# Decoder block: multi-query attention, two-layer LSTM with attention, routed feed-forward

A Trainium2 kernel in raw Bass, and a series of changes to it. Each change is traced through the code, then its result is given.

The kernel runs in phases, each with its own SBUF and PSUM tensors. The attention phase takes 64 pairs of batch rows through a software pipeline: PE, ACT and DVE each run `step(i, u)` for i from -3 to 64, with steps 2 to 59 in a `Fori` loop. In one step PE transposes the normalized input of pair i + 2 into `psK`, computes scores of pair i + 1 in `psSc`, transposes `pr` of pair i through `psT`, and turns the `pv` result of pair i - 1 back to token rows. ACT copies PSUM results to SBUF, while DVE does the max, the subtraction, the reciprocals, the products and the residual add. Counting semaphores, each compared with a threshold linear in i, order all accesses between the engines, including accesses to one PSUM bank.

## The inputs

The reference program's inputs, by name, type and shape:

~~~text
x: float32 [128, 64, 128]
ctx_1024: float32 [128, 64, 128]
L0_attn_Wq: float32 [128, 128]
L0_attn_Wk: float32 [8, 128]
L0_attn_Wv: float32 [8, 128]
L0_xattn_Wi0: float32 [512, 256]
L0_xattn_Wh0: float32 [512, 128]
L0_xattn_bi0: float32 [512]
L0_xattn_bh0: float32 [512]
L0_xattn_Wi1: float32 [512, 128]
L0_xattn_Wh1: float32 [512, 128]
L0_xattn_bi1: float32 [512]
L0_xattn_bh1: float32 [512]
L0_xattn_Wq: float32 [128, 128]
L0_xattn_Wo: float32 [128, 256]
L0_xattn_bo: float32 [128]
L0_ffn_router_W: float32 [128, 8]
L0_ffn_router_b: float32 [8]
L0_ffn_W1: float32 [8, 128, 512]
L0_ffn_b1: float32 [8, 512]
L0_ffn_W2: float32 [8, 512, 128]
L0_ffn_b2: float32 [8, 128]
~~~

## The kernel

This version passes the check below. Parts that the changes do not touch are left out, as marked.

~~~python
from contextlib import ExitStack
import concourse.bass as bass
from concourse import mybir
F32 = mybir.dt.float32
F16 = mybir.dt.float16
BF16 = mybir.dt.bfloat16
I32 = mybir.dt.int32
U32 = mybir.dt.uint32
ALU = mybir.AluOpType
ACT = mybir.ActivationFunctionType
AX = mybir.AxisListType
P = 128
B, T, D = 128, 64, 128
NPAIR = B // 2
NH, DK = 16, 8
HG = 4
EPS = 1e-5
GB = B // 2
GP = GB // 2
NE, FF = 8, 512
FC = FF // P
WIDE = 512 // GP
PAD = (WIDE - 4) // 2
NSPLIT = 24
S = 4096.0
NT = B * T // P + NE
WX0, WA0, WH0, WI1, WH1 = 0, 4, 8, 12, 16
def wait(eng, semaphore, value):
    if not (isinstance(value, int) and value <= 0):
        eng.wait_ge(semaphore, value)
def decoder_kernel(nc, x, ctxT, wqT, wkT, wvT, wi0T, wh0T, bi0, bh0, wi1T, wh1T, bi1, bh1,
                   xwq, woT, bo, rw, rb, w1, b1, w2, b2, out):
    x1_dram = nc.dram_tensor("x1_scratch", [B, T, D], F32, kind="Internal").ap()
    xs_dram = nc.dram_tensor("sorted_x", [NT * P, D], F32, kind="Internal").ap()
    ys_dram = nc.dram_tensor("sorted_y", [NT * P, D], F32, kind="Internal").ap()
    with ExitStack() as persist:
        block_sems = []
        def sem(name):
            block_sems.append(nc.alloc_semaphore(name=name))
            return block_sems[-1]
        def clear_semaphores():
            nc.clear_and_free_semaphores(block_sems)
            nc.all_engine_barrier()
            block_sems.clear()
        def sbp(name, shape, dt=F32):
            return persist.enter_context(nc.sbuf_tensor(name, shape, dt))
# ... lines 47 to 49 left out
        X = sbp("X", [P, NPAIR * D])
        Xp = X[:, :].rearrange("p (n d) -> p n d", d=D)
        XA = X[:, :].rearrange("p (t b) -> p t b", b=B)
        s_const = sem("s_const")
        recurrence_ctx = ExitStack()
        def sbr(name, shape, dt=F32):
            return recurrence_ctx.enter_context(nc.sbuf_tensor(name, shape, dt))
        KH = sbr("KH", [P, 2, B * T], F16)
        VH = sbr("VH", [P, 2, NPAIR, D], F16)
        XT = sbr("XT", [P, 2, T, B], F16)
        WL = sbr("WL", [P, 20, 2, P], F16)
        WO2 = sbr("WO2", [P, 2, P], F16)
        BL = sbr("BL", [P, 2, 4 * P], BF16)
        onesb = sbr("onesb", [P, GB], BF16)
        II = sbr("II", [P, 64])
# ... lines 65 to 73 left out
        with ExitStack() as c1:
            def sb(name, shape, dt=F32):
                return c1.enter_context(nc.sbuf_tensor(name, shape, dt))
            def ps(name, shape, dt=F32):
                return c1.enter_context(nc.psum_tensor(name, shape, dt))
            CT = XT[:, :, :, :].rearrange("p a t b -> p (a t b)").bitcast(F32)
# ... lines 80 to 116 left out
            with nc.Block() as block:
# ... lines 118 to 155 left out
                def _(pool):
                    pool.memset(bb[:, :, :], 0.0).then_inc(s_bz, 1)
                    pool.memset(ident[:, :], 0.0).then_inc(s_const, 1)
                    pool.memset(ones[:, :], 1.0).then_inc(s_const, 1)
                    pool.memset(II[:, :], 0.0).then_inc(s_const, 1)
# ... lines 161 to 173 left out
                def _(pe):
                    pe.wait_ge(s_const, 9)
                    pe.wait_ge(v_mx, 8)
                    nc.tensor.transpose(psS[0:8, 0:P], mx[:, :], ident[:, :]).then_inc(p_sc, 1)
                    pe.wait_ge(v_sc, 2)
                    nc.tensor.matmul(psS[:, 128:136], ones[0:8, :], dg[:, :], start=True, stop=True).then_inc(p_sc, 1)
# ... lines 180 to 193 left out
                def _(dve):
# ... lines 195 to 204 left out
                    for k, w in enumerate((wq_sb, wk_sb, wv_sb)):
                        nc.vector.tensor_reduce(mx[:, 5 + k:6 + k], w[:, :], AX.X, ALU.max,
                                                apply_absolute_value=True).then_inc(v_mx, 1)
                    dve.wait_ge(s_ctx, 16)
                    nc.vector.tensor_reduce(mx[:, 4:5], CT, AX.X, ALU.max,
                                            apply_absolute_value=True).then_inc(v_mx, 1)
                    dve.wait_ge(p_sc, 1)
                    nc.vector.tensor_reduce(mxr[:, :], psS[0:8, 0:P], AX.X, ALU.max).then_inc(v_sc, 1)
                    dve.wait_ge(v_sc, 1)
                    nc.vector.tensor_scalar(dg[:, :], ident[0:8, 0:8], mxr[:, 0:1], None, ALU.mult).then_inc(v_sc, 1)
                    dve.wait_ge(p_sc, 2)
                    n = 2
                    def step(ins):
                        nonlocal n
                        n += 1
                        ins.then_inc(v_sc, 1)
                        dve.wait_ge(v_sc, n)
                    step(nc.vector.tensor_scalar(gm[:, :], psS[:, 128:136], 1e-12, 1e12, ALU.max, ALU.min))
                    step(nc.vector.tensor_scalar(pw[:, :].bitcast(I32), gm[:, :].bitcast(I32), 0x7F800000, None,
                                                 ALU.bitwise_and))
                    step(nc.vector.tensor_scalar(tmp[:, 0:2], pw[:, 0:2], 2.0 ** -13, None, ALU.mult))
                    step(nc.vector.scalar_tensor_tensor(tmp[:, 2:3], pw[:, 4:5], 2.0 ** -6, pw[:, 2:3],
                                                        ALU.mult, ALU.mult))
                    step(nc.vector.tensor_scalar(tmp[:, 4:5], pw[:, 4:5], 2.0 ** -8, 2.0 ** -6, ALU.max, ALU.mult))
                    step(nc.vector.tensor_tensor(tmp[:, 3:4], tmp[:, 4:5], pw[:, 3:4], ALU.mult))
                    step(nc.vector.reciprocal(sc[:, 0:4], tmp[:, 0:4]))
# ... lines 231 to 233 left out
                    dve.wait_ge(s_const, 9)
                    nc.vector.tensor_reduce(pm[:, :], ident[:, :].rearrange("p (h k) -> p h k", h=2), AX.X,
                                            ALU.add).then_inc(v_pm, 1)
                    dve.wait_ge(v_pm, 1)
                    nc.vector.tensor_scalar(
                        smask[:, :].rearrange("p (n h k) -> p n h k", h=2, k=2),
                        pm[:, :].unsqueeze(1).unsqueeze(3).broadcast_to([P, GP, 2, 2]),
                        sc[:, IK:IK + 1], None, ALU.mult).then_inc(v_b, 1)
                    nc.vector.tensor_reduce(par[:, 0:1], ident[0:64, 0:64:2], AX.X, ALU.add).then_inc(v_b, 1)
                    nc.vector.tensor_reduce(par[:, 1:2], ident[0:64, 1:64:2], AX.X, ALU.add).then_inc(v_b, 1)
                    dve.wait_ge(v_b, 3)
                    nc.vector.tensor_scalar(pmask[:, :, :], par[:, :].unsqueeze(2).broadcast_to([64, 2, 64]),
# ... lines 246 to 249 left out
                    def step2(ins):
                        nonlocal n2
                        n2 += 1
                        ins.then_inc(v_b, 1)
                        dve.wait_ge(v_b, n2)
# ... lines 255 to 286 left out
        with ExitStack() as c2:
            def sb(name, shape, dt=F32):
                return c2.enter_context(nc.sbuf_tensor(name, shape, dt))
            def ps(name, shape, dt=F32):
                return c2.enter_context(nc.psum_tensor(name, shape, dt))
            QA = 4
            DOWN = 2.0 ** -18
            wrep = sb("wrep", [P, QA + 1, HG, 4, DK])
            wst = sb("wst", [P, 2, QA + 1, P], F16)
            wvs = sb("wvs", [P, 2, DK], F16)
            m4 = sb("m4", [P, 4])
            lo = sb("lo", [P, 2])
            s2 = sb("s2", [P, 8])
            pmv = sb("pmv", [P, 2])
            ob = sb("ob", [P, 2, 2, DK])
            st6 = sb("st6", [P, NPAIR, 6])
            mv = sb("mv", [P, NPAIR, 2])
# ... lines 304 to 309 left out
            QS = sb("QS", [P, 2, 512], F16)
            KS = sb("KS", [P, 2, P], F16)
            VB = sb("VB", [P, 2, 2, 2, DK])
            pmx = sb("pmx", [P, 2, NH])
            pr = sb("pr", [P, 2, NH, 64])
            prT = sb("prT", [P, 8, P])
            pv = sb("pv", [P, 512])
            rden = sb("rden", [P, NH])
            yv = sb("yv", [P, NH, DK])
            psSc = ps("psSc", [P, 4, 512])
            psQ = ps("psQ", [P, 512])
            psK = ps("psK", [P, 512])
            psT = ps("psT", [P, 2, 512])
            v_c = sem("v_c")
            v_s2 = sem("v_s2")
# ... lines 325 to 335 left out
            v_qs = sem("v_qs")
            v_vb = sem("v_vb")
            p_s = sem("p_s")
            v_m = sem("v_m")
            v_sub = sem("v_sub")
            a_ex = sem("a_ex")
# ... lines 342 to 344 left out
            a_o = sem("a_o")
            p_ot = sem("p_ot")
            v_rd = sem("v_rd")
            v_y = sem("v_y")
            v_x1 = sem("v_x1")
            def has(n):
                return not isinstance(n, int) or 0 <= n < NPAIR
            def run_steps(eng, step):
                for i in range(-3, 2):
                    step(i, i % 2)
                with eng.Fori(2, NPAIR - 5, 2) as i:
                    step(i, 0)
                    step(i + 1, 1)
                for i in range(NPAIR - 4, NPAIR + 1):
                    step(i, i % 2)
            with nc.Block() as block:
                @block.tensor
                def _(pe):
                    pe.wait_ge(v_c, 5)
                    pe.wait_ge(v_w2, QA + 2)
                    def split3(out, w, x, first=0):
                        for k, (a, b) in enumerate(((0, 0), (1, 0), (0, 1))):
                            mm = nc.tensor.matmul(out, w(a), x(b), start=(k == 0), stop=(k == 2))
                        return mm
                    def scores(n, u):
                        for a in range(QA):
                            for b in range(2):
                                for g in range(4):
                                    mm = nc.tensor.matmul(
                                        psSc[64 * b:64 * b + 64, g, 64 * a:64 * a + 64],
                                        QS[32 * g:32 * g + 32, u, a * P + 64 * b:a * P + 64 * b + 64],
                                        KS[32 * g:32 * g + 32, u, 64 * b:64 * b + 64],
                                        start=True, stop=True)
                        return mm
                    def step(i, u):
                        if has(i + 2):
                            n = i + 2
                            pe.wait_ge(v_xn, n + 1)
                            wait(pe, v_qs, n)
                            wait(pe, v_vb, n - 1)
                            nc.tensor.transpose(psK[:, 0:P], xn[:, u, :], ident[:, :]).then_inc(p_xt, 1)
                        if has(i + 1):
                            n = i + 1
                            pe.wait_ge(v_qs, n + 1)
                            wait(pe, v_sub, n)
                            scores(n, 1 - u).then_inc(p_s, 1)
                        if has(i - 1):
                            n = i - 1
                            pe.wait_ge(a_o, n + 1)
                            for k in range(4):
                                mm = nc.tensor.transpose(psT[:, 1, k * P:(k + 1) * P], pv[:, k * P:(k + 1) * P], ident[:, :])
                            mm.then_inc(p_ot, 1)
                        if has(i):
                            pe.wait_ge(a_ex, i + 1)
                            for hp in range(8):
                                if hp == 4:
                                    wait(pe, v_y, 2 * i)
                                mm = nc.tensor.transpose(psT[:, hp // 4, (hp % 4) * P:(hp % 4 + 1) * P],
                                                         pr[:, u, 2 * hp:2 * hp + 2, :].rearrange("p h k -> p (h k)"),
                                                         ident[:, :])
                                if hp % 4 == 3:
                                    mm.then_inc(p_pt, 1)
                        if has(i + 2):
                            n = i + 2
                            pe.wait_ge(a_xh, n + 1)
                            pe.wait_ge(v_xl, n + 1)
                            for a in range(QA):
                                split3(psQ[:, a * P:(a + 1) * P], lambda k: wst[:, k, a, :], lambda k: xh[:, u, k, :])
                            mm = split3(psK[:, P:2 * P], lambda k: wst[:, k, QA, :], lambda k: xh[:, u, k, :])
                        if has(i + 1):
                            for b in range(2):
                                for h in range(2):
                                    mm = split3(psK[64 * h:64 * h + 64, 2 * P + DK * b:2 * P + DK * (b + 1)],
                                                lambda k: xh[:, 1 - u, k, 64 * b:64 * b + 64], lambda k: wvs[:, k, :])
                        if has(i + 2) or has(i + 1):
                            mm.then_inc(p_q, 1)
                        if has(i):
                            pe.wait_ge(v_vb, i + 1)
                            for half in range(2):
                                pe.wait_ge(a_pt, 2 * i + half + 1)
                                for w, c0 in ((VB[:, u, :, :, :], 0), (ob[:, :, :, :], 256)):
                                    for j in range(4):
                                        mm = nc.tensor.matmul(psT[32 * j:32 * j + 32, 0, c0 + half * P:c0 + (half + 1) * P],
                                                              w.rearrange("p a b d -> p (a b d)"), prT[:, 4 * half + j, :],
                                                              start=True, stop=True)
                            mm.then_inc(p_o, 1)
                    run_steps(pe, step)
                @block.scalar
                def _(act):
                    act.wait_ge(v_st, 2 * NPAIR + 1)
                    nc.scalar.activation(sd[:, :], sd[:, :], ACT.Sqrt).then_inc(a_sd, 1)
                    act.wait_ge(v_s2, 6)
                    act.wait_ge(v_c, 5)
                    for a in range(QA + 1):
                        nc.scalar.activation(wst[:, 0, a, :], wrep[:, a, :, :, :].rearrange("p g r d -> p (g r d)"), ACT.Copy,
                                             scale=s2[:, a // QA:a // QA + 1]).then_inc(a_w2, 1)
                    nc.scalar.activation(wvs[:, 0, :], wv_sb[:, :], ACT.Copy, scale=s2[:, 2:3]).then_inc(a_w2, 1)
                    def step(i, u):
                        if has(i - 1):
                            n = i - 1
                            act.wait_ge(p_o, n + 1)
                            wait(act, p_ot, n)
                            nc.scalar.activation(pv[:, :], psT[:, 0, :], ACT.Copy).then_inc(a_o, 1)
                        if has(i + 2):
                            n = i + 2
                            act.wait_ge(p_xt, n + 1)
                            nc.scalar.activation(xh[:, u, 0, :], psK[:, 0:P], ACT.Copy, scale=S).then_inc(a_xh, 1)
                        if has(i):
                            wait(act, p_o, i)
                            for k in range(2):
                                act.wait_ge(p_pt, 2 * i + k + 1)
                                nc.scalar.activation(prT[:, 4 * k:4 * k + 4, :].rearrange("p n t -> p (n t)"),
                                                     psT[:, k, :], ACT.Copy).then_inc(a_pt, 1)
                        if has(i + 2):
                            n = i + 2
                            act.wait_ge(p_q, n + 1)
                            wait(act, v_qs, n)
                            nc.scalar.activation(hq[:, :], psQ[:, :], ACT.Copy, scale=lo[:, 0:1]).then_inc(a_hq, 1)
                            nc.scalar.activation(hk[:, :], psK[:, P:2 * P], ACT.Copy, scale=lo[:, 1:2]).then_inc(a_hq, 1)
                        if has(i + 1):
                            act.wait_ge(v_sub, i + 2)
                            pn = pr[:, 1 - u, :, :].rearrange("p h k -> p (h k)")
# ... lines 467 to 469 left out
                def _(dve):
                    nc.vector.tensor_copy(
                        wrep[:, 0:QA, :, :, :].rearrange("p a g r d -> p (a g) r d"),
                        wq_sb[:, :].rearrange("p (h d) -> p h d", d=DK).unsqueeze(2).broadcast_to([P, NH, 4, DK])).then_inc(v_c, 1)
                    nc.vector.tensor_copy(
                        wrep[:, QA, :, :, :].rearrange("p g r d -> p (g r) d"),
                        wk_sb[:, :].unsqueeze(1).broadcast_to([P, 16, DK])).then_inc(v_c, 1)
                    nc.vector.tensor_reduce(m4[:, :], ident[:, :].rearrange("p (g r d) -> p r g d", g=4, r=4),
                                            AX.XY, ALU.add).then_inc(v_c, 1)
                    for b in range(2):
                        nc.vector.tensor_copy(ob[:, b, :, :], pm[:, :].unsqueeze(2).broadcast_to([P, 2, DK])).then_inc(v_c, 1)
                    dve.wait_ge(v_c, 5)
                    nc.vector.tensor_scalar(s2[:, 5:8], pw[:, 5:8], 2.0 ** -13, None, ALU.mult).then_inc(v_s2, 1)
                    dve.wait_ge(v_s2, 1)
                    nc.vector.reciprocal(s2[:, 0:3], s2[:, 5:8]).then_inc(v_s2, 1)
                    nc.vector.scalar_tensor_tensor(s2[:, 3:4], pw[:, 5:6], 2.0 ** -14 * DK ** -0.5, pw[:, 6:7],
                                                   ALU.mult, ALU.mult).then_inc(v_s2, 1)
                    nc.vector.tensor_scalar(s2[:, 4:5], pw[:, 7:8], 2.0 ** -13 / S, None, ALU.mult).then_inc(v_s2, 1)
# ... lines 488 to 491 left out
                    dve.wait_ge(v_c, 7)
                    nc.vector.tensor_scalar(lo[:, :], lo[:, :], DOWN, None, ALU.mult).then_inc(v_s2, 1)
                    for n in range(NPAIR):
                        nc.vector.bn_stats(st6[:, n, :], Xp[:, n, :]).then_inc(v_st, 1)
                    for n in range(NPAIR):
                        dve.wait_ge(v_st, n + 1)
                        nc.vector.bn_aggr(mv[:, n, :], st6[:, n, :]).then_inc(v_st, 1)
                    dve.wait_ge(v_st, 2 * NPAIR)
                    nc.vector.tensor_scalar(sd[:, :], mv[:, :, 1], EPS, None, ALU.add).then_inc(v_st, 1)
                    for a in range(QA + 1):
                        dve.wait_ge(a_w2, a + 1)
                        nc.vector.scalar_tensor_tensor(wst[:, 1, a, :], wrep[:, a, :, :, :].rearrange("p g r d -> p (g r d)"),
                                                       s2[:, a // QA:a // QA + 1], wst[:, 0, a, :],
                                                       ALU.mult, ALU.subtract).then_inc(v_w2, 1)
                    dve.wait_ge(a_w2, QA + 2)
                    nc.vector.scalar_tensor_tensor(wvs[:, 1, :], wv_sb[:, :], s2[:, 2:3], wvs[:, 0, :],
                                                   ALU.mult, ALU.subtract).then_inc(v_w2, 1)
                    dve.wait_ge(a_sd, 1)
                    nc.vector.reciprocal(rs[:, :], sd[:, :]).then_inc(v_rs, 1)
                    dve.wait_ge(v_rs, 1)
                    dve.wait_ge(v_s2, 6)
                    mvf = mv[:, :, :].rearrange("p n k -> p (n k)")
                    def step(i, u):
                        if has(i + 2):
                            n = i + 2
                            dve.wait_ge(a_xh, n + 1)
                            nc.vector.scalar_tensor_tensor(xh[:, u, 1, :], psK[:, 0:P], S, xh[:, u, 0, :],
                                                           ALU.mult, ALU.subtract).then_inc(v_xl, 1)
                        if has(i + 3):
                            n = i + 3
                            wait(dve, p_xt, n - 1)
                            nc.vector.tensor_scalar(xn[:, 1 - u, :], X[:, bass.ds(n * D, D)], mvf[:, bass.ds(n * 2, 1)],
                                                    rs[:, bass.ds(n, 1)], ALU.subtract, ALU.mult).then_inc(v_xn, 1)
                        if has(i - 1):
                            n = i - 1
                            dve.wait_ge(p_ot, n + 1)
                            for b in range(2):
                                q = slice(64 * b, 64 * b + 64)
                                nc.vector.reciprocal(
                                    rden[q, :].rearrange("p (k h) -> p k h", h=2),
                                    psT[q, 1, 256:512].rearrange("p (k b h d) -> p k b h d", b=2, h=2, d=DK)[:, :, b, :, 0]
                                ).then_inc(v_rd, 1)
                            dve.wait_ge(v_rd, 2 * n + 2)
                            for b in range(2):
                                q = slice(64 * b, 64 * b + 64)
                                nc.vector.tensor_tensor(
                                    yv[q, :, :].rearrange("p (k h) d -> p k h d", h=2),
                                    psT[q, 1, 0:256].rearrange("p (k b h d) -> p k b h d", b=2, h=2, d=DK)[:, :, b, :, :],
                                    rden[q, :].rearrange("p (k h) -> p k h", h=2).unsqueeze(3).broadcast_to([64, 8, 2, DK]),
                                    ALU.mult).then_inc(v_y, 1)
                        if has(i + 1):
                            n = i + 1
                            dve.wait_ge(p_s, n + 1)
                            sv = psSc[:, :, 0:256].rearrange("p g (a k) -> p g a k", a=QA)
                            mxv = pmx[:, 1 - u, :].rearrange("p (g a) -> p g a", g=4)
                            nc.vector.tensor_reduce(mxv, sv, AX.X, ALU.max).then_inc(v_m, 1)
                        if has(i + 1):
                            n = i + 1
                            dve.wait_ge(v_m, n + 1)
                            wait(dve, p_pt, 2 * (n - 1))
                            nc.vector.tensor_tensor(pr[:, 1 - u, :, :].rearrange("p (g a) k -> p g a k", g=4), sv,
                                                    mxv.unsqueeze(3).broadcast_to([P, 4, QA, 64]),
                                                    ALU.subtract).then_inc(v_sub, 1)
                        if has(i - 1):
                            n = i - 1
                            dve.wait_ge(v_y, 2 * n + 2)
                            xrow = X[:, bass.ds(n * D, D)].rearrange("p (a g d) -> p a g d", a=QA, g=4)
                            nc.vector.tensor_tensor(xrow, xrow, yv[:, :, :].rearrange("p (g a) d -> p a g d", g=4),
                                                    ALU.add).then_inc(v_x1, 1)
                        if has(i + 2):
                            n = i + 2
                            dve.wait_ge(a_hq, 2 * n + 2)
                            nc.vector.scalar_tensor_tensor(KS[:, u, :], psK[:, P:2 * P], DOWN, hk[:, :],
                                                           ALU.mult, ALU.subtract)
                            nc.vector.scalar_tensor_tensor(QS[:, u, :], psQ[:, :], DOWN, hq[:, :],
                                                           ALU.mult, ALU.subtract).then_inc(v_qs, 1)
                        if has(i + 1):
                            n = i + 1
                            dve.wait_ge(p_q, n + 2)
                            wait(dve, p_o, n - 1)
                            nc.vector.tensor_tensor(
                                VB[:, 1 - u, :, :, :],
                                psK[:, 256:272].rearrange("p (b d) -> p b d", b=2).unsqueeze(2).broadcast_to([P, 2, 2, DK]),
                                pmv[:, :].unsqueeze(1).unsqueeze(3).broadcast_to([P, 2, 2, DK]),
                                ALU.mult).then_inc(v_vb, 1)
                    run_steps(dve, step)
        clear_semaphores()
        with ExitStack() as c3:
            def sb(name, shape, dt=F32):
                return c3.enter_context(nc.sbuf_tensor(name, shape, dt))
# ... lines 582 to 586 left out
            psX = c3.enter_context(nc.psum_tensor("psX", [P, 2, 512], F32))
# ... lines 588 to 597 left out
            with nc.Block() as block:
                @block.sync
                def _(sync):
                    sync.dma_start(x1_dram.rearrange("(n two) t d -> (two t) n d", two=2), Xp).then_inc(s_x1, 16)
                    sync.wait_ge(s_x1, 16)
                @block.tensor
                def _(pe):
                    for c in range(NC4):
                        if c >= 2:
                            pe.wait_ge(v_xt, c - 1)
                        for n in range(4):
                            pe.wait_ge(v_xn, 4 * c + n + 1)
                            mm = nc.tensor.transpose(psX[:, c % 2, n * P:(n + 1) * P], xn[:, (4 * c + n) % 8, :], ident[:, :])
                        mm.then_inc(p_xt, 1)
                def parts(part, c):
                    return XT[:, part, :, 8 * c:8 * c + 8].rearrange("p t b -> p b t")
                @block.scalar
                def _(act):
                    act.wait_ge(v_st3z, 1)
                    nc.scalar.activation(sd[:, :], sd[:, :], ACT.Sqrt).then_inc(a_sd, 1)
                    for c in range(NC4):
                        act.wait_ge(p_xt, c + 1)
                        nc.scalar.activation(parts(0, c), psX[:, c % 2, :].rearrange("p (b t) -> p b t", t=T),
                                             ACT.Copy, scale=S).then_inc(a_xt, 1)
# ... lines 622 to 647 left out
        with ExitStack() as c4:
            def sb(name, shape, dt=F32):
                return c4.enter_context(nc.sbuf_tensor(name, shape, dt))
            class Group:
                pass
            G = []
            for g in range(2):
# ... lines 655 to 675 left out
                ps = lambda n: c4.enter_context(nc.psum_tensor(f"{n}_{t}", [P, 512], F32))
# ... lines 677 to 711 left out
            def run_halves(half, eng):
                half(G[0], None, 0, None)
                half(G[1], G[0], 0, 0)
                half(G[0], G[1], 1, 0)
                with eng.Fori(1, T - 1) as t:
                    half(G[1], G[0], t, t)
                    half(G[0], G[1], t + 1, t)
                half(G[1], G[0], T - 1, T - 1)
                half(None, G[1], None, T - 1)
            with nc.Block() as block:
                @block.sync
                def _(sync):
                    sync.wait_ge(v_zt, 1)
                    for k in range(NT // 8):
                        sync.dma_start(xs_dram[k * 8 * P:(k + 1) * 8 * P, :].rearrange("(p j) d -> p (j d)", j=8),
                                       zt[:, :]).then_inc(d_z, 16)
                    sync.wait_ge(d_z, 16 * (NT // 8))
                @block.tensor
                def _(pe):
                    pe.wait_ge(s_zero, 18)
                    def gates(q, layer, blk, mov, parts=((0, 0), (1, 0), (0, 1))):
                        for j in range(4):
                            for w, m in parts:
                                mm = nc.tensor.matmul(q.z[layer][:, j * GB:(j + 1) * GB], WL[:, blk + j, w, :],
                                                      mov[m], start=False, stop=False, skip_group_check=True)
                        return mm
                    def gates_as_ready(q, layer, blk, mov, ready, t):
                        wait(pe, ready, 2 * t - 1)
                        gates(q, layer, blk, mov, ((0, 0), (1, 0)))
                        wait(pe, ready, 2 * t)
                        return gates(q, layer, blk, mov, ((0, 1),))
                    def bias(q, layer):
                        for j in range(4):
                            nc.tensor.matmul(q.z[layer][:, j * GB:(j + 1) * GB], BL[:, layer, j * P:(j + 1) * P],
                                             onesb[:, :], start=(j == 0), stop=False, skip_group_check=True)
                    def early0h(q):
                        bias(q, 0)
                        gates(q, 0, WH0, [q.h[0][:, 0:GB, k] for k in range(2)])
                    def early0x(q, t):
                        pe.wait_ge(q.s_xs, t + 1)
                        gates(q, 0, WX0, [q.xs[:, k, :] for k in range(2)]).then_inc(q.s_xu, 1)
                    def early1(q):
                        bias(q, 1)
                        gates(q, 1, WH1, [q.h[1][:, 0:GB, k] for k in range(2)])
                    def half(L, A, lt, at):
                        last = isinstance(at, int) and at == T - 1
                        def scores(n0, n1):
                            for n in range(n0, n1):
                                pair = A.g * GP + n
                                for k in range(2):
                                    mm = nc.tensor.matmul(A.S[:, WIDE * n:WIDE * (n + 1)],
                                                          KH[:, k, pair * P:(pair + 1) * P],
                                                          A.h[1][:, 2 * n:2 * n + WIDE // 2, :].rearrange("p b k -> p (b k)"),
                                                          start=(k == 0), stop=(k == 1))
                            return mm
# ... lines 767 to 785 left out
                        if A:
                            pe.wait_ge(A.s_pe, at + 1)
                            nc.tensor.transpose(A.S[:, 128:256], A.pe[:, :], ident[:, :]).then_inc(A.s_pt, 1)
                            if not last:
                                early0x(A, at + 1)
# ... lines 791 to 809 left out
                def _(act):
                    def half(L, A, lt, at):
                        def gate_tanh(l):
                            act.wait_ge(L.s_z[l], lt + 1)
                            nc.scalar.activation(L.gt[l][:, :, :].rearrange("p g b -> p (g b)"), L.z[l][:, 0:4 * GB],
                                                 ACT.Tanh, scale=sc[:, I0 + l:I0 + l + 1]).then_inc(L.s_tg[l], 1)
                        def out_gate(l):
                            act.wait_ge(L.s_tg[l], lt + 1)
                            nc.scalar.activation(L.os[l][:, :], L.gt[l][:, 3, :], ACT.Copy, scale=S / 2,
                                                 bias=S / 2).then_inc(L.s_os[l], 1)
                        def cell_tanh(l):
                            act.wait_ge(L.s_c[l], lt + 1)
                            nc.scalar.activation(L.tc[l][:, :], L.c[l][:, :], ACT.Tanh, scale=0.5).then_inc(L.s_tc[l], 1)
# ... lines 823 to 834 left out
                        if A:
                            act.wait_ge(A.s_ar, at + 1)
                            wait(act, A.s_ao, at)
                            nc.scalar.activation(A.a32[:, :], A.ar[:, :], ACT.Tanh, bias=bo_sb[:, 0:1],
                                                 scale=sc[:, IV:IV + 1]).then_inc(A.s_ta, 1)
# ... lines 840 to 854 left out
                    def half(L, A, lt, at):
                        if L:
                            if not (isinstance(lt, int) and lt == T - 1):
                                pool.wait_ge(L.s_xu, lt + 1)
                                pool.tensor_copy(L.xs[:, :, :], XTn(L, lt + 1)).then_inc(L.s_xs, 1)
                        if A:
                            pool.wait_ge(A.s_ta, at + 1)
                            pool.tensor_copy(X[:, bass.ds(at * B + A.g * GB, GB)], A.a32[:, :]).then_inc(A.s_ao, 1)
                    def XTn(L, t):
                        return XTf[:, :, bass.ds(t * B + L.g * GB, GB)]
# ... lines 865 to 876 left out
                def _(dve):
                    dve.wait_ge(s_zero, 18)
                    def half(L, A, lt, at):
# ... lines 880 to 888 left out
                        def hidden(l):
                            dve.wait_ge(L.s_tc[l], lt + 1)
                            dve.wait_ge(L.s_os[l], lt + 1)
                            nc.vector.tensor_tensor(L.h[l][:, 0:GB, 0], L.os[l][:, :], L.tc[l][:, :],
                                                    ALU.mult).then_inc(L.s_h[l], 1)
                            nc.vector.tensor_tensor(L.h32[l][:, :], L.os[l][:, :], L.tc[l][:, :],
                                                    ALU.mult).then_inc(L.s_h32[l], 1)
                        def hidden_low(l):
                            dve.wait_ge(L.s_h32[l], lt + 1)
                            dve.wait_ge(L.s_h[l], 2 * lt + 1)
                            nc.vector.tensor_tensor(L.h[l][:, 0:GB, 1], L.h32[l][:, :], L.h[l][:, 0:GB, 0],
                                                    ALU.subtract).then_inc(L.s_h[l], 1)
# ... lines 901 to 933 left out
                        if A:
                            dve.wait_ge(A.s_mx, at + 1)
                            nc.vector.tensor_reduce(A.ar[:, :].rearrange("p (n b) -> p n b", b=2), A.Mv,
                                                    AX.X, ALU.add).then_inc(A.s_ar, 1)
                        if A:
                            dve.wait_ge(A.s_ta, at + 1)
# ... lines 940 to 946 left out
        with ExitStack() as c5:
            def sb(name, shape, dt=F32):
                return c5.enter_context(nc.sbuf_tensor(name, shape, dt))
            def ps(name, shape, dt=F32):
                return c5.enter_context(nc.psum_tensor(name, shape, dt))
            X2 = sb("X2", [P, T, D])
            XN = X[:, :].rearrange("p (t d) -> p t d", d=D)
# ... lines 954 to 1027 left out
            NCH = T // 4
            x_rows = xs_dram.rearrange("(j p) d -> p j d", p=P)
            y_rows = ys_dram.rearrange("(j p) d -> p j d", p=P)
            with nc.Block() as block:
                @block.sync
                def _(sync):
# ... lines 1034 to 1041 left out
                    def load(j, u):
                        wait(sync, p_xt, j - 1)
                        sync.dma_start(xg[:, u, :], x_rows[:, bass.ds(j, 1), :].rearrange("p j d -> p (j d)")).then_inc(d_xg[u], 16)
                    def store(j, u):
                        sync.wait_ge(v_ys, j + 1)
                        sync.dma_start(y_rows[:, bass.ds(j, 1), :].rearrange("p j d -> p (j d)"), ys[:, u, :]).then_inc(d_ys[u], 16)
# ... lines 1048 to 1050 left out
                    def two(j):
                        load(j + 2, 0)
                        store(j, 0)
                        load(j + 3, 1)
                        store(j + 1, 1)
# ... lines 1056 to 1081 left out
                def _(pe):
# ... lines 1083 to 1089 left out
                    def logits(c):
                        pe.wait_ge(a_t, c + 1)
                        for n in range(4):
                            t = 4 * c + n
                            mm = nc.tensor.matmul(psL[:, t * NE:(t + 1) * NE], xT[:, c % 2, n * P:(n + 1) * P], rw_sb[:, :],
                                                  start=True, stop=True)
                        mm.then_inc(p_l, 1)
# ... lines 1097 to 1112 left out
                    def turn(j, u):
                        pe.wait_ge(d_xg[u], 8 * (j - u) + 16)
                        wait(pe, a_xt, j - 1)
                        nc.tensor.transpose(psX[:, u, 0:P], xg[:, u, :], ident[:, :]).then_inc(p_xt, 1)
                    def hidden(j, u):
                        col = pe.value_load(etab[0:1, 0, bass.ds(j, 1)], min_val=0, max_val=(NE - 1) * FF)
                        pe.wait_ge(a_xt, j + 1)
                        wait(pe, v_hb, j - 1)
                        nc.tensor.matmul(psH[:, u, :], xgT[:, u, :], w1_sb[:, bass.ds(col, FF)],
                                         start=True, stop=True).then_inc(p_h, 1)
                    def turn_hidden(j, u):
                        pe.wait_ge(v_hb, j + 1)
                        wait(pe, a_ht, j - 1)
                        for c in range(FC):
                            mm = nc.tensor.transpose(psHT[:, u, c * P:(c + 1) * P], hb[:, u, c * P:(c + 1) * P], ident[:, :])
                        mm.then_inc(p_ht, 1)
                    def output(j, u):
                        col = pe.value_load(etab[0:1, 0, bass.ds(j, 1)], min_val=0, max_val=(NE - 1) * FF)
                        pe.wait_ge(a_ht, j + 1)
                        wait(pe, v_ys, j - 1)
                        for c in range(FC):
                            mm = nc.tensor.matmul(psY[:, u, 0:P], hT[:, u, c, :], w2_sb[:, bass.ds(col + c * P, P)],
                                                  start=(c == 0), stop=(c == FC - 1))
                        mm.then_inc(p_y, 1)
# ... lines 1137 to 1139 left out
                    def step(j, u):
                        turn(j + 1, 1 - u)
                        turn_hidden(j, u)
                        hidden(j + 1, 1 - u)
                        output(j, u)
# ... lines 1145 to 1153 left out
                def _(act):
# ... lines 1155 to 1163 left out
                    def turned(j, u):
                        act.wait_ge(p_xt, j + 1)
                        wait(act, p_h, j - 1)
                        nc.scalar.activation(xgT[:, u, :], psX[:, u, 0:P], ACT.Copy).then_inc(a_xt, 1)
                    def relu(j, u):
                        act.wait_ge(p_ht, j + 1)
                        wait(act, p_y, j - 1)
                        nc.scalar.activation(hT[:, u, :, :].rearrange("p c n -> p (c n)"), psHT[:, u, :],
                                             ACT.Relu).then_inc(a_ht, 1)
                    turned(0, 0)
                    def step(j, u):
                        turned(j + 1, 1 - u)
                        relu(j, u)
# ... lines 1177 to 1184 left out
                def _(dve):
# ... lines 1186 to 1211 left out
                    def step(ins):
                        nonlocal k
                        k += 1
                        ins.then_inc(v_r, 1)
                        dve.wait_ge(v_r, k)
# ... lines 1217 to 1260 left out
                    def add_b1(j, u):
                        col = dve.value_load(etab[0:1, 0, bass.ds(j, 1)], min_val=0, max_val=(NE - 1) * FF)
                        dve.wait_ge(p_h, j + 1)
                        wait(dve, p_ht, j - 1)
                        nc.vector.tensor_tensor(hb[:, u, :], psH[:, u, :], b1_sb[:, bass.ds(col, FF)], ALU.add).then_inc(v_hb, 1)
                    def add_b2(j, u):
                        col = dve.value_load(etab[0:1, 1, bass.ds(j, 1)], min_val=0, max_val=(NE - 1) * D)
                        dve.wait_ge(p_y, j + 1)
                        wait(dve, d_ys[u], 8 * (j - u))
                        nc.vector.tensor_tensor(ys[:, u, :], psY[:, u, 0:P], b2_sb[:, bass.ds(col, D)], ALU.add).then_inc(v_ys, 1)
                    add_b1(0, 0)
                    def step2(j, u):
                        add_b1(j + 1, 1 - u)
                        add_b2(j, u)
# ... lines 1275 to 1287 left out
def kernel(**inputs):
# ... lines 1289 to 1309 left out
    for name, a in arrays.items():
        a = c(a)
        feed[f"in_{name}"] = a
        aps[name] = nc.dram_tensor(f"in_{name}", a.shape, mybir.dt.from_np(a.dtype), kind="ExternalInput").ap()
    o = nc.dram_tensor("out_0", [B, T, D], F32, kind="ExternalOutput").ap()
# ... lines 1315 to 1318 left out
~~~

## The check

Each version is built for the chip and then run in the instruction-level simulator with its race detector on. The run must end, and the outputs must be finite and agree with the reference within bounds. A version can fail by a data race (a PSUM bank conflict among them), a semaphore race, a deadlock, NaN or inf, wrong values, a read of memory that it has not written, or a refusal by the build. The simulator fills memory that was never written with NaN and refuses most reads of bytes that still belong to an earlier tile.

## Change 1, to the kernel above

~~~diff
--- before.py
+++ after.py
@@ -391,8 +391,10 @@
                         if has(i - 1):
                             n = i - 1
                             pe.wait_ge(a_o, n + 1)
+                            wait(pe, v_y, 2 * n)
                             for k in range(4):
-                                mm = nc.tensor.transpose(psT[:, 1, k * P:(k + 1) * P], pv[:, k * P:(k + 1) * P], ident[:, :])
+                                c0 = 256 + k % 2 * P
+                                mm = nc.tensor.transpose(psSc[:, k // 2, c0:c0 + P], pv[:, k * P:(k + 1) * P], ident[:, :])
                             mm.then_inc(p_ot, 1)
                         if has(i):
                             pe.wait_ge(a_ex, i + 1)
@@ -412,6 +414,7 @@
                                 split3(psQ[:, a * P:(a + 1) * P], lambda k: wst[:, k, a, :], lambda k: xh[:, u, k, :])
                             mm = split3(psK[:, P:2 * P], lambda k: wst[:, k, QA, :], lambda k: xh[:, u, k, :])
                         if has(i + 1):
+                            wait(pe, v_vb, i + 1)
                             for b in range(2):
                                 for h in range(2):
                                     mm = split3(psK[64 * h:64 * h + 64, 2 * P + DK * b:2 * P + DK * (b + 1)],
@@ -522,6 +525,14 @@
                             wait(dve, p_xt, n - 1)
                             nc.vector.tensor_scalar(xn[:, 1 - u, :], X[:, bass.ds(n * D, D)], mvf[:, bass.ds(n * 2, 1)],
                                                     rs[:, bass.ds(n, 1)], ALU.subtract, ALU.mult).then_inc(v_xn, 1)
+                        if has(i + 1):
+                            n = i + 1
+                            dve.wait_ge(p_s, n + 1)
+                            if has(i - 1):
+                                dve.wait_ge(p_ot, i)
+                            sv = psSc[:, :, 0:256].rearrange("p g (a k) -> p g a k", a=QA)
+                            mxv = pmx[:, 1 - u, :].rearrange("p (g a) -> p g a", g=4)
+                            nc.vector.tensor_reduce(mxv, sv, AX.X, ALU.max).then_inc(v_m, 1)
                         if has(i - 1):
                             n = i - 1
                             dve.wait_ge(p_ot, n + 1)
@@ -529,22 +540,16 @@
                                 q = slice(64 * b, 64 * b + 64)
                                 nc.vector.reciprocal(
                                     rden[q, :].rearrange("p (k h) -> p k h", h=2),
-                                    psT[q, 1, 256:512].rearrange("p (k b h d) -> p k b h d", b=2, h=2, d=DK)[:, :, b, :, 0]
+                                    psSc[q, 1, 256:512].rearrange("p (k b h d) -> p k b h d", b=2, h=2, d=DK)[:, :, b, :, 0]
                                 ).then_inc(v_rd, 1)
                             dve.wait_ge(v_rd, 2 * n + 2)
                             for b in range(2):
                                 q = slice(64 * b, 64 * b + 64)
                                 nc.vector.tensor_tensor(
                                     yv[q, :, :].rearrange("p (k h) d -> p k h d", h=2),
-                                    psT[q, 1, 0:256].rearrange("p (k b h d) -> p k b h d", b=2, h=2, d=DK)[:, :, b, :, :],
+                                    psSc[q, 0, 256:512].rearrange("p (k b h d) -> p k b h d", b=2, h=2, d=DK)[:, :, b, :, :],
                                     rden[q, :].rearrange("p (k h) -> p k h", h=2).unsqueeze(3).broadcast_to([64, 8, 2, DK]),
                                     ALU.mult).then_inc(v_y, 1)
-                        if has(i + 1):
-                            n = i + 1
-                            dve.wait_ge(p_s, n + 1)
-                            sv = psSc[:, :, 0:256].rearrange("p g (a k) -> p g a k", a=QA)
-                            mxv = pmx[:, 1 - u, :].rearrange("p (g a) -> p g a", g=4)
-                            nc.vector.tensor_reduce(mxv, sv, AX.X, ALU.max).then_inc(v_m, 1)
                         if has(i + 1):
                             n = i + 1
                             dve.wait_ge(v_m, n + 1)
~~~

The change moves the `pv` transposes from bank 1 of `psT` to the upper halves of `psSc` banks 0 and 1, adds `v_y`, `v_vb` and `p_ot` waits, and puts the max reduction before the reciprocals. Two things are to be checked: whether no PE write to those `psSc` banks overlaps a DVE read of them, and whether every added wait can be met in all steps.

In step i `scores` writes columns 0 to 255 of all four `psSc` banks; the transposes then write columns 256 to 511, k = 0, 1 in bank 0 and k = 2, 3 in bank 1, where `yv` and `rden` read them. The max waits for `p_s` at i + 2 and `p_ot` at i, and the TensorE page of the Trainium skill says matmuls complete in program order, so both writes are finished. `scores` of step i + 1 waits for `v_sub` at i + 2 and `v_qs` at i + 3, and `QS` stands behind DVE's own `v_y` wait. The next transposes wait for `v_y` at 2i. In step 63, without `scores`, `a_o` at 63 follows ACT's `v_sub` wait for 64. No write overlaps a read.

`wait(pe, v_y, 2 * n)` asks for 2i - 2, given by the `yv` products of step i - 1. `wait(pe, v_vb, i + 1)` asks for the `VB` of step i - 1, which needs `p_q` at i + 2 and `p_o` at i - 1, both from earlier PE steps. PE raises `p_ot` to i before it waits at `hp == 4`. Every wait is met.

Verdict: it passes the check.

Result: the version passed the check.

## Change 2, on top of change 1

~~~diff
--- before.py
+++ after.py
@@ -399,8 +399,6 @@
                         if has(i):
                             pe.wait_ge(a_ex, i + 1)
                             for hp in range(8):
-                                if hp == 4:
-                                    wait(pe, v_y, 2 * i)
                                 mm = nc.tensor.transpose(psT[:, hp // 4, (hp % 4) * P:(hp % 4 + 1) * P],
                                                          pr[:, u, 2 * hp:2 * hp + 2, :].rearrange("p h k -> p (h k)"),
                                                          ident[:, :])
~~~

The change removes the PE wait on `v_y` that came before the fifth `pr` transpose, the first into bank 1 of `psT`. Two things are to be checked: whether every earlier read of `psT[:, 1, :]` is finished before these transposes by the remaining waits, and whether no other buffer, such as `psK` or `yv`, depended on the removed wait for its ordering.

In the version it starts from, DVE takes numerators and denominators from `psSc`. Bank 1 of `psT` is written by the transposes with hp from 4 to 7 and read by ACT's second copy into `prT`. That copy raises `a_pt` to 2i in step i - 1, and the last `pe.wait_ge(a_pt, 2 * i + half + 1)` of PE's step i - 1 asks for exactly 2(i - 1) + 2 = 2i. PE passes it before the transposes of step i begin. Every earlier read of bank 1 is finished.

`psK` has its own line: `wait(pe, v_vb, i + 1)` stands before the value matmuls and asks for the `VB` of step i - 1. In step 62, where the `has(i + 2)` waits are absent, it asks for 63, the count after step 61. `yv` is written and read on DVE, with `dve.wait_ge(v_y, 2 * n + 2)` between. The `pv` transposes into `psSc` carry `wait(pe, v_y, 2 * n)`, which asks for the `yv` products of step i - 1. Each buffer keeps an ordering line without the removed one.

Verdict: it passes the check.

Result: the version passed the check.

## Change 3, on top of change 2

~~~diff
--- before.py
+++ after.py
@@ -412,7 +412,6 @@
                                 split3(psQ[:, a * P:(a + 1) * P], lambda k: wst[:, k, a, :], lambda k: xh[:, u, k, :])
                             mm = split3(psK[:, P:2 * P], lambda k: wst[:, k, QA, :], lambda k: xh[:, u, k, :])
                         if has(i + 1):
-                            wait(pe, v_vb, i + 1)
                             for b in range(2):
                                 for h in range(2):
                                     mm = split3(psK[64 * h:64 * h + 64, 2 * P + DK * b:2 * P + DK * (b + 1)],
~~~

The change removes the PE wait on `v_vb` before the `wvs` matmuls that write the value columns of `psK`. Two things are to be checked: whether the `v_vb` wait under `has(i + 2)` orders the previous `VB` read before these writes in the looped steps, and whether another wait does so in the step where `has(i + 1)` holds and `has(i + 2)` does not.

`VB` is first made in step -1, so `v_vb` stands at i + 1 after step i - 1. Under `has(i + 2)`, n = i + 2 and `wait(pe, v_vb, n - 1)` asks for that i + 1 before PE touches `psK`. The value matmuls come later in the same PE step, so through step 61 the previous `VB` read is finished.

In step 62, `has(64)` is false and `has(63)` is true, so that wait is absent. PE's waits before the value matmuls are `v_qs` at 64, `v_sub` at 63, `a_o` at 62, `v_y` at 122 and `a_ex` at 63. The DVE counts are met by `QS`, the subtraction and the `yv` products of step 61, all issued before the `VB` of step 61; ACT's step 61 waits for `v_sub` at 63. PE's last `v_vb` wait, in step 61, asked for 62, the `VB` of step 60.

So DVE can be reading `psK[:, 256:272]` for pair 62 while PE writes the same columns for pair 63. The PSUM page of the Trainium skill calls two engines in one bank and quadrant a collision.

Verdict: it fails with a data race.

Result: the version failed with a data race.

~~~text
PsumBankConflict: PSUM bank conflict (core 0): PE WRITE(psK) and the earlier DVE READ(psK) both use PSUM bank 5, partitions 0-31, and nothing orders them: the earlier instruction is DVE instruction #1001 and engine PE is only synchronized with DVE instructions through #1000. Two engines may not access one 2048-byte PSUM bank within the same 32-partition quadrant at the same time, reads included and whether or not their bytes overlap (here partitions 0-127 on DVE and 0-63 on PE): the bank is one single-ported RAM per partition and the hardware does not arbitrate. On trn2 the NEFF runs to completion and NRT reports TRAINIUM_NC_ERROR_TYPE_PSUM_COLLISION (NRT_EXEC_COMPLETED_WITH_ERR, code 1004), a colliding read can return corrupted data and a colliding Activation or DVE write is mostly dropped; measured for every pairing of a PE write, an Activation read or write and a DVE read or write in one block, clean across quadrants and across banks. Order the two with a semaphore wait, or put them on different banks. (neuron-cc's scheduler fences such pairs, in a pass concourse does not run; Tile serializes the accesses to each PSUM bank.)
[cut]
~~~

## Change 4, to the kernel above

~~~diff
--- before.py
+++ after.py
@@ -412,6 +412,7 @@
                                 split3(psQ[:, a * P:(a + 1) * P], lambda k: wst[:, k, a, :], lambda k: xh[:, u, k, :])
                             mm = split3(psK[:, P:2 * P], lambda k: wst[:, k, QA, :], lambda k: xh[:, u, k, :])
                         if has(i + 1):
+                            wait(pe, v_vb, i + 1)
                             for b in range(2):
                                 for h in range(2):
                                     mm = split3(psK[64 * h:64 * h + 64, 2 * P + DK * b:2 * P + DK * (b + 1)],
~~~

The change adds a PE wait for `v_vb` to reach `i + 1` before the `wvs` matmuls that write the value columns of `psK`. Two things are to be checked: whether the DVE can produce that `VB` count without a `p_q` or `p_o` increment that PE issues only after the wait, and whether the threshold is right in the first, looped and last steps.

The new wait in step i asks for the `VB` that DVE makes in step i - 1. That `VB` waits for `p_q` at i + 2, raised at the end of the projections in PE step i - 1, and for `p_o` at i - 1, raised in PE step i - 2. Ahead of it in DVE's step i - 1 stand waits for `a_xh` at i + 2, `p_xt` at i + 1, `p_ot` at i - 1, `p_s` at i + 1, `p_pt` at 2i - 2 and `a_hq` at 2i + 4; ACT's copies up to `a_hq` need `p_xt` at i + 2, `p_pt` at 2i and `p_q` at i + 2. All these PE increments come from step i - 1 or earlier, ahead of the new wait in PE's order. No circle closes.

In step -1 the threshold is 0, the helper `wait` emits nothing for it, and no earlier `VB` exists. In steps 0 to 61 the threshold i + 1 equals that of `wait(pe, v_vb, n - 1)` with n = i + 2, which PE has already passed. In step 62 it is 63, the count after step 61, and DVE makes 64 `VB` writes in all. Each threshold names exactly the previous `VB` and is reached.

Verdict: it passes the check.

Result: the version passed the check.
